# A change to a kernel

A Trainium2 kernel in raw Bass. Each change is traced through the code before it is run; then its result is given, and at the end why.

## The inputs

From the reference program:

~~~python
kernel_name = 'mk_cond_seq_d2_seqx_r4_b43e31'
~~~

The reference program's inputs, by name, type and shape:

~~~text
x: float32 [32, 256, 256]
cond_1024: float32 [32, 256]
L0_cond_w_norm1: float32 [256]
L0_cond_t1_w1: float32 [256, 256]
L0_cond_t1_b1: float32 [256]
L0_cond_t1_w2: float32 [256, 512]
L0_cond_t1_b2: float32 [512]
L0_cond_w_norm2: float32 [256]
L0_cond_t2_w1: float32 [256, 256]
L0_cond_t2_b1: float32 [256]
L0_cond_t2_w2: float32 [256, 512]
L0_cond_t2_b2: float32 [512]
L0_cond_wq: float32 [256, 256]
L0_cond_bq: float32 [256]
L0_cond_wk: float32 [256, 256]
L0_cond_bk: float32 [256]
L0_cond_wv: float32 [256, 256]
L0_cond_bv: float32 [256]
L0_cond_wo: float32 [256, 256]
L0_cond_bo: float32 [256]
L0_cond_w_gate: float32 [256, 1024]
L0_cond_w_up: float32 [256, 1024]
L0_cond_w_down: float32 [1024, 256]
L1_cond_ln_g: float32 [256]
L1_cond_ln_b: float32 [256]
L1_cond_Wg: float32 [256, 256]
L1_cond_bg: float32 [256]
L1_cond_Wb: float32 [256, 256]
L1_cond_bb: float32 [256]
L1_cond_Wqkv: float32 [768, 256]
L1_cond_bqkv: float32 [768]
L1_cond_Wp: float32 [256, 256]
L1_cond_bp: float32 [256]
L1_cond_W1: float32 [1024, 256]
L1_cond_b1: float32 [1024]
L1_cond_W2: float32 [256, 1024]
L1_cond_b2: float32 [256]
~~~

## The kernel

This version passes the check below. Parts that the changes do not touch are left out, as marked.

~~~python
from contextlib import ExitStack
import numpy as np
import concourse.bass as bass
from concourse import mybir
ALU = mybir.AluOpType
ACT = mybir.ActivationFunctionType
AX_X = mybir.AxisListType.X
F32 = mybir.dt.float32
F32R = mybir.dt.float32r
P = 128
B = 32
S = 256
D = 256
H = 16
HD = D // H
FF = 1024
KT = D // P
TT = S // P
FT = FF // P
PAIRS = FT // 2
# ... lines 21 to 23 left out
WCOLS = KT * 1024
EPS = 1e-5
RING = 3
FIRST_LOOPED, LAST_LOOPED = 3, 30
# ... lines 28 to 50 left out
class Events:
    def __init__(self, sem, layer):
# ... lines 53 to 55 left out
        self.gs_loaded = sem(f"gs_loaded{layer}")
        self.stack0 = sem(f"stack0{layer}")
        self.stack1 = sem(f"stack1{layer}")
        self.rows0 = sem(f"rows0{layer}")
        self.rows1 = sem(f"rows1{layer}")
        self.swapped = sem(f"swapped{layer}")
        self.s_made = sem(f"s_made{layer}")
        self.maxed = sem(f"maxed{layer}")
        self.t_made = sem(f"t_made{layer}")
        self.exped = sem(f"exped{layer}")
        self.pv_made = sem(f"pv_made{layer}")
        self.o_taken = sem(f"o_taken{layer}")
        self.o_turned = sem(f"o_turned{layer}")
        self.o_normed = sem(f"o_normed{layer}")
        self.a_turned = sem(f"a_turned{layer}")
        self.a_high = sem(f"a_high{layer}")
        self.a_low = sem(f"a_low{layer}")
        self.out_made = sem(f"out_made{layer}")
        self.res_added = sem(f"res_added{layer}")
        self.msA = sem(f"msA{layer}")
        self.rstdA = sem(f"rstdA{layer}")
        self.scaledA = sem(f"scaledA{layer}")
        self.turnedA = sem(f"turnedA{layer}")
        self.affineA = sem(f"affineA{layer}")
        self.highA = sem(f"highA{layer}")
        self.lowA = sem(f"lowA{layer}")
        self.msB = sem(f"msB{layer}")
        self.rstdB = sem(f"rstdB{layer}")
        self.scaledB = sem(f"scaledB{layer}")
        self.turnedB = sem(f"turnedB{layer}")
        self.affineB = sem(f"affineB{layer}")
        self.highB = sem(f"highB{layer}")
        self.lowB = sem(f"lowB{layer}")
        self.qk_made = sem(f"qk_made{layer}")
        self.qk_biased = sem(f"qk_biased{layer}")
        self.coss = sem(f"coss{layer}")
        self.sins = sem(f"sins{layer}")
        self.roped = sem(f"roped{layer}")
        self.qk_high = sem(f"qk_high{layer}")
        self.qk_low = sem(f"qk_low{layer}")
        self.v_made = sem(f"v_made{layer}")
        self.v_taken = sem(f"v_taken{layer}")
        self.m_turned = sem(f"m_turned{layer}")
        self.m_taken = sem(f"m_taken{layer}")
        self.gate_made = sem(f"gate_made{layer}")
        self.up_made = sem(f"up_made{layer}")
        self.gelued = sem(f"gelued{layer}")
        self.multed = sem(f"multed{layer}")
        self.h_high = sem(f"h_high{layer}")
        self.h_low = sem(f"h_low{layer}")
        self.down_made = sem(f"down_made{layer}")
        self.ffn_added = sem(f"ffn_added{layer}")
        self.ffn_copied = sem(f"ffn_copied{layer}")
        self.shifted = sem(f"shifted{layer}")
        self.scaled_row = sem(f"scaled_row{layer}")
        self.finished = sem(f"finished{layer}")
        self.link = sem(f"link{layer}")
def build_program(nc, x, w_all, w_small, vecs, condT, rows, tables, out):
    mid = nc.dram_tensor("mid", (B, S, D), F32, kind="Internal").ap()
    gs_rows = nc.dram_tensor("gs_rows", (B, 2 * D), F32, kind="Internal").ap()
    with ExitStack() as ctx:
        def sb(name, shape, dt=F32):
            return ctx.enter_context(nc.sbuf_tensor(name, shape, dt))
        def sem(name):
            return ctx.enter_context(nc.semaphore(name))
        wh = [sb(f"wh{c}", [P, WCOLS], F32R) for c in range(4)]
        wl = [sb(f"wl{c}", [P, WCOLS], F32R) for c in range(4)]
# ... lines 123 to 129 left out
        hid_h = sb("hid_h", [P, FT, S], F32R)
        hid_l = sb("hid_l", [P, FT, S], F32R)
        probs = sb("probs", [P, 2, TT, 4, S])
        val = sb("val", [P, RING, TT, H, HD + 1])
        rope = sb("rope", [P, 2, S])
        x_in = sb("x_in", [P, TT, D])
        x_res = sb("x_res", [P, TT, D])
        x_mid = sb("x_mid", [P, TT, D])
        x_ffn = sb("x_ffn", [P, TT, D])
        xn = sb("xn", [P, TT, D])
        nf = sb("nf", [P, KT, S])
        nah, nal = sb("nah", [P, KT, S], F32R), sb("nal", [P, KT, S], F32R)
        nbh, nbl = sb("nbh", [P, KT, S], F32R), sb("nbl", [P, KT, S], F32R)
        qk = sb("qk", [P, KT, 2, S])
        qk_sw = sb("qk_sw", [P, 2, S])
        qk_hl = sb("qk_hl", [P, KT, 4, S], F32R)
        gated = sb("gated", [P, 2, 2, S])
        oT = sb("oT", [P, 4, S])
# ... lines 148 to 154 left out
        attn = xn
        xnA = [x_in, qk_sw]
# ... lines 157 to 164 left out
        mxT = sb("mxT", [8, 2, S], F32R)
        st6 = [sb("st6a", [P, TT, 6]), sb("st6b", [P, TT, 6])]
        mv = [sb("mva", [P, TT, 2]), sb("mvb", [P, TT, 2])]
        ms = [sb("msa", [P, TT]), sb("msb", [P, TT])]
        rstd = [sb("rstda", [P, TT]), sb("rstdb", [P, TT])]
        mhalf = sb("mhalf", [P, TT])
        zero = sb("zero", [P, TT])
# ... lines 172 to 177 stand in the diff
        vectors_in = sem("vectors_in")
        staged = [sem(f"chunk{c}_in") for c in range(4)]
# ... lines 180 to 195 left out
        ev = [Events(sem, 0), Events(sem, 1)]
        def at(b):
            return slice(b, b + 1) if isinstance(b, int) else bass.ds(b, 1)
        def act_of(b):
            return not isinstance(b, int) or 0 <= b < B
        def wait(eng, s, b, per, c):
            if isinstance(b, int):
                if b >= B:
                    b, c = B - 1, per
                if b * per + c > 0:
                    eng.wait_ge(s, b * per + c)
            elif per == 1:
                eng.wait_ge(s, b + c)
            else:
# ... lines 210 to 227 stand in the diff
            uses = USES[L]
            u = [x[0] for x in uses].index(name)
            return d_bank[(m * len(uses) + u) % 3]
        def wait_dense(eng, L, i, name):
            uses = USES[L]
            n = len(uses)
            u = [x[0] for x in uses].index(name)
            for back in range(1, 2 * n):
                k = u - 3 * back
                it, slot = k // n, k % n
# ... lines 238 to 244 stand in the diff
                wait(eng, s, b, per, c)
                return
# ... lines 247 to 253 stand in the diff
                    step(r + j, (FIRST_LOOPED + j) % RING)
            for i in range(LAST_LOOPED, last_iteration(L) + 1):
                step(i, i % RING)
        block = ctx.enter_context(nc.Block())
# ... lines 258 to 269 stand in the diff
            pe.wait_ge(consts, 3)
            pe.wait_ge(vectors_in, 16 * 5)
            for net in range(2):
                for m in range(KT):
                    for k in range(KT):
                        last = mm(bank[0][:, (net * 2 + m) * B:(net * 2 + m + 1) * B],
# ... lines 276 to 306 left out
            for L in range(2):
                n = ev[L]
                ah, al = wh[0], wl[0]
# ... lines 310 to 348 left out
                def o_turn(i, m, b, tt):
                    o = dense(L, i, m, f"o{tt}")
                    wait(pe, n.o_taken, b, 4, 4)
                    wait_dense(pe, L, i, f"o{tt}")
                    for g in range(4):
                        last = turn(o[:, g * P:(g + 1) * P], oT[:, g, tt * P:(tt + 1) * P])
                    last.then_inc(n.o_turned, 1)
                def x_turn(i, m, b, name, src, ready, per, made):
# ... lines 357 to 363 left out
                def project_qk(i, m, b, t):
# ... lines 365 to 374 left out
                def project_v(i, m, b):
# ... lines 376 to 382 left out
                def project_out(i, m, b):
# ... lines 384 to 387 left out
                    for tt in range(TT):
# ... lines 389 to 391 left out
                        last = mm(o[:, tt * D:(tt + 1) * D], ones_r[:, :], obias[:, L, :], start=False, stop=True,
                                  skip_group_check=True)
                    last.then_inc(n.out_made, 1)
                def max_turn(i, m, b, half):
# ... lines 396 to 402 left out
                def ffn_in(i, m, b, name, w_h, w_l, p, made):
                    o = dense(L, i, m, name)
                    if name == "G0":
                        wait(pe, n.highB, b, 1, 1)
                        wait(pe, n.lowB, b, 1, 1)
                    wait_dense(pe, L, i, name)
                    for f in range(2):
                        c = (2 * p + f) * P
# ... lines 411 to 427 stand in the diff
                        if act_of(i):
                            scores(i, r_s, h)
                        if act_of(i - 1):
# ... lines 431 to 469 stand in the diff
            V = nc.vector
            links = [0]
# ... lines 472 to 534 left out
            for L in range(2):
# ... lines 536 to 570 left out
                def scale_x(b, which, src, dst, ready, done):
# ... lines 572 to 579 left out
                def halves(b, hi, lo, ready, high, low, used):
                    wait(dve, ready, b, 2, 2)
                    used()
                    V.tensor_copy(hi[:, :, :], nf[:, :, :]).then_inc(high, 1)
                    wait(dve, high, b, 1, 1)
                    V.tensor_tensor(lo[:, :, :], nf[:, :, :], hi[:, :, :].bitcast(F32), ALU.subtract).then_inc(low, 1)
                def norm_o(i, m, b, tt):
# ... lines 587 to 598 left out
                def attn_low(i, m, b):
                    o = dense(L, i, m, "oT")
                    wait(dve, n.a_high, b, 1, 1)
                    wait(dve, n.out_made, b - 1, 1, 1)
                    V.tensor_tensor(atl[:, :, :], o[:, :].rearrange("p (t n) -> p t n", t=KT), ath[:, :, :].bitcast(F32),
                                    ALU.subtract).then_inc(n.a_low, 1)
                def add_res(i, m, b):
# ... lines 606 to 608 left out
                    if L == 0:
                        wait(dve, n.ffn_copied, b - 1, 1, 1)
                    else:
                        wait(dve, n.shifted, b - 1, 1, 1)
                    V.tensor_tensor(x_mid[:, :, :], o[:, :].rearrange("p (t n) -> p t n", t=TT), x_res[:, :, :],
                                    ALU.add).then_inc(n.res_added, 1)
                    wait(dve, n.res_added, b, 1, 1)
                def times_cos(b, t):
                    wait(dve, n.qk_biased, b, 4, 2 * t + 2)
                    wait(dve, n.swapped, b, 128, 64 * t + 64)
                    V.tensor_tensor(qk[:, t, :, :], qk[:, t, :, :], rope[:, 0:1, :].broadcast_to([P, 2, S]),
# ... lines 620 to 637 stand in the diff
                    wait(dve, n.up_made, b, 4, p + 1)
                    V.tensor_tensor(gated[:, p % 2, :, :], gated[:, p % 2, :, :], o[:, :].rearrange("p (t n) -> p t n", t=2),
                                    ALU.mult).then_inc(n.multed, 1)
                def hid_lower(b, p):
                    wait(dve, n.h_high, b, 4, p + 1)
                    V.tensor_tensor(hid_l[:, 2 * p:2 * p + 2, :], gated[:, p % 2, :, :], hid_h[:, 2 * p:2 * p + 2, :].bitcast(F32),
                                    ALU.subtract).then_inc(n.h_low, 1)
                def scale_row(b):
                    wait(dve, n.scaledB, b, 2, 2)
                    wait(dve, n.gs_loaded, b, 16, 16)
# ... lines 648 to 706 stand in the diff
            A = nc.scalar.activation
            act.wait_ge(vectors_in, 16 * 5)
# ... lines 709 to 719 left out
            for L in range(2):
# ... lines 721 to 733 left out
                def affine(i, m, b, name, which, made, done, free):
                    o = dense(L, i, m, name)
                    wait(act, made, b, 1, 1)
                    free()
                    for t in range(KT):
                        A(nf[:, t, :], o[:, t * S:(t + 1) * S], ACT.Identity, scale=mod[:, which, t, at(b)],
                          bias=mod[:, which + 1, t, at(b)]).then_inc(done, 1)
                def attn_high(i, m, b):
                    o = dense(L, i, m, "oT")
                    wait(act, n.a_turned, b, 1, 1)
                    wait(act, n.out_made, b - 1, 1, 1)
                    A(ath[:, :, :], o[:, :].rearrange("p (t n) -> p t n", t=KT), ACT.Copy).then_inc(n.a_high, 1)
# ... lines 746 to 756 stand in the diff
                          bias=vec[:, c:c + 1]).then_inc(n.qk_biased, 1)
                def qk_higher(b, t):
                    if L == 0:
                        wait(act, n.roped, b, 2, t + 1)
                    else:
                        wait(act, n.qk_biased, b, 4, 2 * t + 2)
                    wait(act, n.stack0 if t == 0 else n.stack1, b - 1, 96, 96)
                    A(qk_hl[:, t, 1:3, :], qk[:, t, :, :], ACT.Copy).then_inc(n.qk_high, 1)
                def take_m(i, m, b, half):
                    o = dense(L, i, m, "m" + "AB"[half])
                    wait(act, n.m_turned, b, 2, half + 1)
                    wait(act, n.rows0 if half == 0 else n.rows1, b - 1, 32, 32)
                    A(mxT[:, half, :], o[0:8, 0:S], ACT.Copy).then_inc(n.m_taken, 1)
                def take_v(i, m, b, r):
                    o = dense(L, i, m, "V")
                    wait(act, n.v_made, b, 1, 1)
                    wait(act, n.pv_made, b - RING, 4, 4)
                    A(val[:, r, :, :, 0:HD], o[:, :].rearrange("p (t h c) -> p t h c", t=TT, h=H),
                      ACT.Copy).then_inc(n.v_taken, 1)
                def gelu(i, m, b, p):
# ... lines 777 to 832 stand in the diff
            G = nc.gpsimd
            G.memset(ident[:, :], 0.0).then_inc(consts, 1)
            pool.wait_ge(consts, 2)
            G.affine_select(out=ident[:, :], in_=ident[:, :], compare_op=ALU.not_equal, fill=1.0, base=0,
                            pattern=[[-1, P]], channel_multiplier=1).then_inc(consts, 1)
            pool.wait_ge(presets, 2)
            for L in range(2):
                n = ev[L]
                def root(b, which, made, done, used, per):
                    wait(pool, made, b, 6, 6)
                    wait(pool, used, b - 1, per, per)
                    G.tensor_tensor(rstd[which][:, :], ms[which][:, :], mhalf[:, :], ALU.pow).then_inc(done, 1)
# ... lines 845 to 854 stand in the diff
                            wait(pool, n.gs_loaded, i - 2, 16, 16)
                            wait(pool, n.scaledB, i - 2, 2, 2)
                            wait(pool, n.stored, i - 3, 16, 16)
                            G.tensor_tensor(x_outs[1], x_mid[:, :, :], gs[:, 1:2, :].broadcast_to([P, TT, D]),
                                            ALU.add).then_inc(n.shifted, 1)
                            wait(pool, n.shifted, i - 2, 1, 1)
                            wait(pool, n.scaled_row, i - 2, 1, 1)
                            G.tensor_tensor(x_outs[1], x_outs[1], x_ffn[:, :, :], ALU.add).then_inc(n.finished, 1)
                    if L == 0:
# ... lines 864 to 869 stand in the diff
                            G.tensor_tensor(x_ffn[:, :, :], x_mid[:, :, :], zero[:, :].unsqueeze(2).broadcast_to([P, TT, D]),
                                            ALU.add).then_inc(n.ffn_copied, 1)
                run(pool, L, step)
        @block.sync
        def _(sp):
# ... lines 875 to 883 left out
            for L in range(2):
# ... lines 885 to 889 left out
                def load_x(b):
                    wait(sp, n.turnedA if L == 0 else n.scaledA, b - 1, 1 if L == 0 else 2, 1 if L == 0 else 2)
                    sp.dma_start(x_in[:, :, :], tokens(src, b)).then_inc(n.x_loaded, 16)
                def load_res(b):
                    wait(sp, n.res_added, b - 1, 1, 1)
                    sp.dma_start(x_res[:, :, :], tokens(src, b)).then_inc(n.res_loaded, 16)
                def load_gs(b):
                    wait(sp, n.finished, b - 1, 1, 1)
                    sp.dma_start(gs.rearrange("p a n -> p (a n)"),
# ... lines 899 to 906 stand in the diff
                    wait(sp, n.t_made, b - RING, H, H)
                    for par in range(2):
                        for piece, js in enumerate((slice(1, 3), slice(1, 4, 2), slice(0, 3, 2))):
                            p0 = 64 * par + HD * piece
                            sp.dma_start(stack[p0:p0 + HD, r, HALF * t:HALF * (t + 1), :, :].bitcast(F32),
                                         qk_hl[64 * par:64 * par + 64, t, js, :].bitcast(F32))\
                              .then_inc(n.stack0 if t == 0 else n.stack1, 16)
                def max_rows(b, r, half):
                    wait(sp, n.m_taken, b, 2, half + 1)
                    for par in range(2):
                        p0 = 64 * par + ROWS
                        sp.dma_start(stack[p0:p0 + 1, r, HALF * half:HALF * (half + 1), 0, :].bitcast(F32),
# ... lines 919 to 959 stand in the diff
                    for r in range(RING):
                        for par in range(2):
# ... lines 962 to 972 stand in the diff
def kernel(**inputs):
# ... lines 974 to 983 left out
    q1, k1, v1 = (qkv[:, :, j].reshape(D, D).T for j in range(3))
# ... lines 985 to 1021 left out
~~~

## The check

Each version is built for the chip and then run in the instruction-level simulator with its race detector on. The run must end, and the outputs must be finite and agree with the reference within bounds. A version can fail by a data race, a semaphore race, a deadlock, NaN or inf, wrong values, a read of memory that it has not written, or a refusal by the build. The simulator fills memory that was never written with NaN and refuses most reads of bytes that still belong to an earlier tile. The race detector takes semaphore waits and drains, with what follows from them, as order. Queue order serves between TensorE's matmuls and transposes, except in the row-tile case below; on another engine it does not order a compute instruction's write after an earlier compute instruction's read, whatever the distance. It also counts as data races, when nothing orders them, two engines on one PSUM bank and 32-partition quadrant, reads included; two matmuls from different row tiles of one tiling mode into one bank and quadrant; and two Pool instructions in which different Q7 cores both read or both write the same 16 partitions, the cores being counted from each operand's start partition. A wait on an engine's compute instruction covers its earlier compute instructions. Most reads of SBUF or PSUM bytes last written under another tensor's name are refused, padding included.

## Change 1, to the kernel above

~~~diff
--- before.py
+++ after.py
@@ -172,6 +172,7 @@
         turn_mark = sb("turn_mark", [P, 1])
         rc = sb("rc", [P, TT, H])
         x_outs = [x_ffn, gated[:, 1]]
+        swaps = [qk_sw[:, :, :], gated[:, 1]]
         gs = gated[:, 0]
         bank = [ctx.enter_context(nc.psum_tensor(f"bank{k}", [P, 512], F32)) for k in range(8)]
         s_bank, t_bank, o_bank, d_bank = bank[0:2], bank[2:4], bank[4], bank[5:8]
@@ -210,18 +211,19 @@
                 eng.wait_ge(s, b * per + c)
         def ring_uses(L):
             n = ev[L]
-            uses = [("o0", -2, n.o_normed, 2, 1), ("o1", -2, n.o_normed, 2, 2), ("TA", 1, n.affineA, 2, 2),
-                    ("oT", -2, n.a_low, 1, 1), ("q0", 1, n.qk_biased, 4, 2), ("out", -2, n.res_added, 1, 1),
-                    ("q1", 1, n.qk_biased, 4, 4)]
             if L == 0:
-                uses += [("TB", -2, n.affineB, 2, 2), ("dn", -3, n.ffn_added, 1, 1)]
-            uses += [("mA", 0, n.m_taken, 2, 1), ("V", 1, n.v_taken, 1, 1)]
-            if L == 0:
-                uses += [("G0", -2, n.gelued, 4, 1), ("U0", -2, n.multed, 4, 1)]
-            uses += [("mB", 0, n.m_taken, 2, 2)]
-            if L == 0:
-                for p in range(1, PAIRS):
-                    uses += [(f"G{p}", -2, n.gelued, 4, p + 1), (f"U{p}", -2, n.multed, 4, p + 1)]
+                uses = [("out", -2, n.res_added, 1, 1), ("d0", -3, n.ffn_added, 2, 1), ("q0", 1, n.qk_biased, 4, 2),
+                        ("q1", 1, n.qk_biased, 4, 4), ("TB", -2, n.affineB, 2, 2), ("d1", -3, n.ffn_added, 2, 2),
+                        ("mA", 0, n.m_taken, 2, 1), ("V", 1, n.v_taken, 1, 1), ("TA", 2, n.affineA, 2, 2),
+                        ("G0", -2, n.gelued, 4, 1), ("U0", -2, n.multed, 4, 1), ("mB", 0, n.m_taken, 2, 2),
+                        ("G1", -2, n.gelued, 4, 2), ("U1", -2, n.multed, 4, 2), ("o0", -1, n.o_normed, 2, 1),
+                        ("o1", -1, n.o_normed, 2, 2), ("G2", -2, n.gelued, 4, 3), ("U2", -2, n.multed, 4, 3),
+                        ("oT", -1, n.a_low, 1, 1), ("G3", -2, n.gelued, 4, 4), ("U3", -2, n.multed, 4, 4)]
+            else:
+                uses = [("q0", 1, n.qk_biased, 4, 2), ("o0", -2, n.o_normed, 2, 1), ("o1", -2, n.o_normed, 2, 2),
+                        ("q1", 1, n.qk_biased, 4, 4), ("oT", -2, n.a_low, 1, 1), ("V", 1, n.v_taken, 1, 1),
+                        ("out", -2, n.res_added, 1, 1), ("mA", 0, n.m_taken, 2, 1), ("TA", 2, n.affineA, 2, 2),
+                        ("mB", 0, n.m_taken, 2, 2)]
             return uses
         USES = [ring_uses(0), ring_uses(1)]
         def dense(L, i, m, name):
@@ -238,7 +240,7 @@
                 _, off, s, per, c = uses[slot]
                 b = i + it + off
                 if isinstance(i, int):
-                    if i + it < -1:
+                    if i + it < -2:
                         return
                     if not act_of(b):
                         continue
@@ -247,7 +249,7 @@
         def last_iteration(L):
             return 34 if L == 0 else 33
         def run(eng, L, step):
-            for i in range(-1, FIRST_LOOPED):
+            for i in range(-2, FIRST_LOOPED):
                 step(i, i % RING)
             with eng.Fori(FIRST_LOOPED, LAST_LOOPED - RING + 1, RING) as r:
                 for j in range(RING):
@@ -258,12 +260,12 @@
         @block.tensor
         def _(pe):
             mm = nc.tensor.matmul
-            def exact(o, pairs, start=True):
+            def exact(o, pairs, start=True, stop=True):
                 n = len(pairs)
                 for k, ((ah, al), (bh, bl)) in enumerate(pairs):
                     mm(o, ah, bh, start=start and k == 0, stop=False, skip_group_check=True)
                     mm(o, al, bh, start=False, stop=False, skip_group_check=True)
-                    last = mm(o, ah, bl, start=False, stop=k == n - 1, skip_group_check=True)
+                    last = mm(o, ah, bl, start=False, stop=stop and k == n - 1, skip_group_check=True)
                 return last
             def turn(o, a):
                 return mm(o, a, ident[:, :], start=True, stop=True, is_transpose=True)
@@ -411,17 +413,55 @@
                         last = exact(o[:, f * S:(f + 1) * S], [((w(w_h, k, c, c + P), w(w_l, k, c, c + P)),
                                                                (nbh[:, k, :], nbl[:, k, :])) for k in range(KT)])
                     last.then_inc(made, 1)
-                def ffn_out(i, m, b):
-                    o = dense(L, i, m, "dn")
-                    wait(pe, n.h_low, b, 4, 4)
-                    wait(pe, n.h_high, b, 4, 4)
-                    wait_dense(pe, L, i, "dn")
-                    for tt in range(TT):
-                        c = slice(tt * P, (tt + 1) * P)
-                        last = exact(o[:, tt * D:(tt + 1) * D], [((hid_h[:, k, c], hid_l[:, k, c]),
-                                                                 (wh[3][:, k * D:(k + 1) * D], wl[3][:, k * D:(k + 1) * D]))
-                                                                for k in range(FT)])
-                    last.then_inc(n.down_made, 1)
+                def ffn_out(i, m, b, tt, part):
+                    o = dense(L, i, m, f"d{tt}")
+                    if tt == 0 and part == 0:
+                        wait(pe, n.h_low, b, 4, 4)
+                        wait(pe, n.h_high, b, 4, 4)
+                    if part == 0:
+                        wait_dense(pe, L, i, f"d{tt}")
+                    c = slice(tt * P, (tt + 1) * P)
+                    for k in range(part * FT // 2, (part + 1) * FT // 2):
+                        last = exact(o[:, 0:D], [((hid_h[:, k, c], hid_l[:, k, c]),
+                                                  (wh[3][:, k * D:(k + 1) * D], wl[3][:, k * D:(k + 1) * D]))],
+                                     start=k == 0, stop=k == FT - 1)
+                    if part == 1:
+                        last.then_inc(n.down_made, 1)
+                def ffn_pair(i, m, p):
+                    if act_of(i - 2):
+                        ffn_in(i, m, i - 2, f"G{p}", wh[1], wl[1], p, n.gate_made)
+                        ffn_in(i, m, i - 2, f"U{p}", wh[2], wl[2], p, n.up_made)
+                def dense_work(i, m, h):
+                    if L == 0:
+                        if h == 0 and act_of(i - 2):
+                            project_out(i, m, i - 2)
+                        if h in (1, 3, 6, 8) and act_of(i - 3):
+                            ffn_out(i, m, i - 3, h // 6, h in (3, 8))
+                        if h in (2, 4) and act_of(i + 1):
+                            project_qk(i, m, i + 1, h // 4)
+                        if h == 5 and act_of(i - 2):
+                            x_turn(i, m, i - 2, "TB", xn, n.scaledB, TT, n.turnedB)
+                        if h == 9 and act_of(i):
+                            max_turn(i, m, i, 0)
+                        if h == 10 and act_of(i + 1):
+                            project_v(i, m, i + 1)
+                        if h == 13 and act_of(i + 2):
+                            x_turn(i, m, i + 2, "TA", xnA[L], n.scaledA, TT, n.turnedA)
+                    else:
+                        if h in (0, 3) and act_of(i + 1):
+                            project_qk(i, m, i + 1, h // 3)
+                        if h in (1, 2) and act_of(i - 2):
+                            o_turn(i, m, i - 2, h - 1)
+                        if h == 4 and act_of(i - 2):
+                            x_turn(i, m, i - 2, "oT", attn, n.o_normed, TT, n.a_turned)
+                        if h == 6 and act_of(i + 1):
+                            project_v(i, m, i + 1)
+                        if h == 7 and act_of(i - 2):
+                            project_out(i, m, i - 2)
+                        if h == 9 and act_of(i):
+                            max_turn(i, m, i, 0)
+                        if h == 11 and act_of(i + 2):
+                            x_turn(i, m, i + 2, "TA", xnA[L], n.scaledA, TT, n.turnedA)
                 def step(i, m):
                     r_s, r_t = m, (m - 1) % RING
                     for h in range(H):
@@ -431,39 +471,22 @@
                             scores_t(i - 1, r_t, h)
                             if h in (5, 9, 13):
                                 pv(i - 1, r_t, h // 4 - 1)
-                        if h == 0 and act_of(i - 2):
-                            o_turn(i, m, i - 2, 0)
-                        if h == 1 and act_of(i - 2):
-                            o_turn(i, m, i - 2, 1)
-                        if h == 2 and act_of(i + 1):
-                            x_turn(i, m, i + 1, "TA", xnA[L], n.scaledA, TT, n.turnedA)
-                        if h == 3 and act_of(i - 2):
-                            x_turn(i, m, i - 2, "oT", attn, n.o_normed, TT, n.a_turned)
-                        if h == 4 and act_of(i + 1):
-                            project_qk(i, m, i + 1, 0)
-                        if h == 5 and act_of(i - 2):
-                            project_out(i, m, i - 2)
-                        if h == 6 and act_of(i + 1):
-                            project_qk(i, m, i + 1, 1)
-                        if L == 0 and h == 8 and act_of(i - 2):
-                            x_turn(i, m, i - 2, "TB", xn, n.scaledB, TT, n.turnedB)
-                        if L == 0 and h == 8 and act_of(i - 3):
-                            ffn_out(i, m, i - 3)
-                        if h == 9 and act_of(i):
-                            max_turn(i, m, i, 0)
-                        if h == 12 and act_of(i + 1):
-                            project_v(i, m, i + 1)
-                    if L == 0 and act_of(i - 2):
-                        ffn_in(i, m, i - 2, "G0", wh[1], wl[1], 0, n.gate_made)
-                        ffn_in(i, m, i - 2, "U0", wh[2], wl[2], 0, n.up_made)
+                        dense_work(i, m, h)
+                    if L == 0:
+                        ffn_pair(i, m, 0)
                     if act_of(i):
                         max_turn(i, m, i, 1)
                     if act_of(i - 1):
                         pv(i - 1, r_t, 3)
-                    if L == 0 and act_of(i - 2):
-                        for p in range(1, PAIRS):
-                            ffn_in(i, m, i - 2, f"G{p}", wh[1], wl[1], p, n.gate_made)
-                            ffn_in(i, m, i - 2, f"U{p}", wh[2], wl[2], p, n.up_made)
+                    if L == 0:
+                        ffn_pair(i, m, 1)
+                        if act_of(i - 1):
+                            o_turn(i, m, i - 1, 0)
+                            o_turn(i, m, i - 1, 1)
+                        ffn_pair(i, m, 2)
+                        if act_of(i - 1):
+                            x_turn(i, m, i - 1, "oT", attn, n.o_normed, TT, n.a_turned)
+                        ffn_pair(i, m, 3)
                 run(pe, L, step)
         @block.vector
         def _(dve):
@@ -620,18 +643,17 @@
                                     ALU.mult).then_inc(n.coss, 1)
                 def times_sin(b, t):
                     wait(dve, n.swapped, b, 128, 64 * t + 64)
-                    V.tensor_tensor(qk_sw[:, :, :], qk_sw[:, :, :], rope[:, 1:2, :].broadcast_to([P, 2, S]),
-                                    ALU.mult).then_inc(n.sins, 1)
+                    V.tensor_tensor(swaps[t], swaps[t], rope[:, 1:2, :].broadcast_to([P, 2, S]), ALU.mult).then_inc(n.sins, 1)
                 def qk_lower(b, t):
                     wait(dve, n.qk_high, b, 2, t + 1)
                     V.tensor_tensor(qk_hl[:, t, 0:4:3, :], qk[:, t, :, :], qk_hl[:, t, 1:3, :].bitcast(F32),
                                     ALU.subtract).then_inc(n.qk_low, 1)
-                def add_ffn(i, m, b):
-                    o = dense(L, i, m, "dn")
-                    wait(dve, n.down_made, b, 1, 1)
-                    wait(dve, n.ffn_copied, b, 1, 1)
-                    V.tensor_tensor(x_ffn[:, :, :], o[:, :].rearrange("p (t n) -> p t n", t=TT), x_ffn[:, :, :],
-                                    ALU.add).then_inc(n.ffn_added, 1)
+                def add_ffn(i, m, b, tt):
+                    o = dense(L, i, m, f"d{tt}")
+                    wait(dve, n.down_made, b, 2, tt + 1)
+                    if tt == 0:
+                        wait(dve, n.ffn_copied, b, 1, 1)
+                    V.tensor_tensor(x_ffn[:, tt, :], o[:, 0:D], x_ffn[:, tt, :], ALU.add).then_inc(n.ffn_added, 1)
                 def gate_up(i, m, b, p):
                     o = dense(L, i, m, f"U{p}")
                     wait(dve, n.gelued, b, 4, p + 1)
@@ -648,59 +670,77 @@
                     V.tensor_tensor(xn2[:, :, :], xn2[:, :, :], gs[:, 0:1, :].broadcast_to([P, TT, D]),
                                     ALU.mult).then_inc(n.scaled_row, 1)
                 xn2 = x_ffn
+                def input_halves(i):
+                    def used(b=i + 1):
+                        wait(dve, n.v_made, b, 1, 1)
+                    halves(i + 2, nah, nal, n.affineA, n.highA, n.lowA, used)
+                def ffn_mult(i, m, p):
+                    if act_of(i - 2):
+                        gate_up(i, m, i - 2, p)
+                        hid_lower(i - 2, p)
+                def more_of_layer1(i, m, h):
+                    if h == 1 and act_of(i - 2):
+                        add_res(i, m, i - 2)
+                        stats(i - 2, 1, x_mid, n.msB)
+                    if h == 3 and act_of(i - 2):
+                        wait(dve, n.a_turned, i - 2, 1, 1)
+                        scale_x(i - 2, 1, x_mid, xn, n.rstdB, n.scaledB)
+                    if h in (5, 9) and act_of(i - 3):
+                        add_ffn(i, m, i - 3, h // 6)
+                    if h in (6, 8) and act_of(i + 1):
+                        times_cos(i + 1, h // 8)
+                        times_sin(i + 1, h // 8)
+                    if h == 7 and act_of(i - 2):
+                        def usedb(b=i - 3):
+                            wait(dve, n.up_made, b, 4, 4)
+                        halves(i - 2, nbh, nbl, n.affineB, n.highB, n.lowB, usedb)
+                    if h in (10, 12) and act_of(i + 1):
+                        qk_lower(i + 1, h // 12)
+                    if h == 10 and act_of(i + 2):
+                        stats(i + 2, 0, x_in, n.msA)
+                    if h == 12 and act_of(i + 2):
+                        scale_x(i + 2, 0, x_in, xnA[L], n.rstdA, n.scaledA)
+                def more_of_layer2(i, m, h):
+                    if h in (1, 2) and act_of(i - 2):
+                        norm_o(i, m, i - 2, h - 1)
+                    if h in (3, 6) and act_of(i + 1):
+                        qk_lower(i + 1, h // 6)
+                    if h == 5 and act_of(i - 2):
+                        attn_low(i, m, i - 2)
+                    if h == 6 and act_of(i + 2):
+                        stats(i + 2, 0, x_in, n.msA)
+                    if h == 8 and act_of(i - 2):
+                        add_res(i, m, i - 2)
+                        stats(i - 2, 1, x_mid, n.msB)
+                    if h == 9 and act_of(i + 2):
+                        wait(dve, n.turnedA, i + 1, 1, 1)
+                        scale_x(i + 2, 0, x_in, xnA[L], n.rstdA, n.scaledA)
+                    if h == 11 and act_of(i - 2):
+                        wait(dve, n.finished, i - 3, 1, 1)
+                        scale_x(i - 2, 1, x_mid, xn2, n.rstdB, n.scaledB)
+                        scale_row(i - 2)
+                    if h == 12 and act_of(i + 2):
+                        input_halves(i)
                 def step(i, m):
                     for h in range(H):
                         if act_of(i):
                             maxima(i, h)
-                        if h == 0 and act_of(i + 1):
-                            stats(i + 1, 0, x_in, n.msA)
-                        if h == 1:
-                            if act_of(i - 2):
-                                norm_o(i, m, i - 2, 0)
-                            if act_of(i + 1):
-                                if L == 1:
-                                    wait(dve, n.turnedA, i, 1, 1)
-                                scale_x(i + 1, 0, x_in, xnA[L], n.rstdA, n.scaledA)
-                        if h == 2 and act_of(i - 2):
-                            norm_o(i, m, i - 2, 1)
-                        if h == 3 and act_of(i + 1):
-                            def used(b=i):
-                                wait(dve, n.v_made, b, 1, 1)
-                            halves(i + 1, nah, nal, n.affineA, n.highA, n.lowA, used)
-                        if h == 4 and act_of(i - 2):
-                            attn_low(i, m, i - 2)
-                        if h == 6:
-                            if act_of(i - 2):
-                                add_res(i, m, i - 2)
-                                stats(i - 2, 1, x_mid, n.msB)
-                        if h == 7 and act_of(i - 2):
-                            if L == 0:
-                                wait(dve, n.a_turned, i - 2, 1, 1)
-                                scale_x(i - 2, 1, x_mid, xn, n.rstdB, n.scaledB)
-                            else:
-                                wait(dve, n.finished, i - 3, 1, 1)
-                                scale_x(i - 2, 1, x_mid, xn2, n.rstdB, n.scaledB)
-                                scale_row(i - 2)
-                        if L == 0 and h == 9 and act_of(i - 3):
-                            add_ffn(i, m, i - 3)
-                        if L == 0 and h == 8 and act_of(i + 1):
-                            times_cos(i + 1, 0)
-                            times_sin(i + 1, 0)
-                        if L == 0 and h == 10 and act_of(i - 2):
-                            def usedb(b=i - 3):
-                                wait(dve, n.up_made, b, 4, 4)
-                            halves(i - 2, nbh, nbl, n.affineB, n.highB, n.lowB, usedb)
-                        if L == 0 and h == 12 and act_of(i + 1):
-                            times_cos(i + 1, 1)
-                            times_sin(i + 1, 1)
-                        if h == (12 if L == 0 else 8) and act_of(i + 1):
-                            qk_lower(i + 1, 0)
-                        if h == (15 if L == 0 else 10) and act_of(i + 1):
-                            qk_lower(i + 1, 1)
-                    if L == 0 and act_of(i - 2):
-                        for p in range(PAIRS):
-                            gate_up(i, m, i - 2, p)
-                            hid_lower(i - 2, p)
+                        if L == 0:
+                            more_of_layer1(i, m, h)
+                        else:
+                            more_of_layer2(i, m, h)
+                    if L == 0:
+                        if act_of(i + 2):
+                            input_halves(i)
+                        ffn_mult(i, m, 0)
+                        ffn_mult(i, m, 1)
+                        if act_of(i - 1):
+                            norm_o(i, m, i - 1, 0)
+                            norm_o(i, m, i - 1, 1)
+                        ffn_mult(i, m, 2)
+                        if act_of(i - 1):
+                            attn_low(i, m, i - 1)
+                        ffn_mult(i, m, 3)
                 run(dve, L, step)
         @block.scalar
         def _(act):
@@ -746,11 +786,9 @@
                 def qk_bias(i, m, b, t):
                     o = dense(L, i, m, f"q{t}")
                     wait(act, n.qk_made, b, 2, t + 1)
-                    if L == 0 and t == 0:
-                        wait(act, n.roped, b - 1, 2, 2)
                     wait(act, n.qk_low, b - 1, 2, t + 1)
                     if L == 0 and t == 1:
-                        wait(act, n.roped, b, 2, 1)
+                        wait(act, n.h_low, b - 4, 4, 4)
                     for q in range(2):
                         c = V_BQK[L] + 2 * t + q
                         A(qk[:, t, q, :], o[:, q * S:(q + 1) * S], ACT.Identity,
@@ -777,56 +815,79 @@
                     o = dense(L, i, m, f"G{p}")
                     wait(act, n.gate_made, b, 4, p + 1)
                     wait(act, n.h_low, b, 4, p - 1)
+                    if p == 1:
+                        wait(act, n.roped, b + 3, 2, 2)
                     A(gated[:, p % 2, :, :], o[:, :].rearrange("p (t n) -> p t n", t=2), ACT.Gelu).then_inc(n.gelued, 1)
                 def hid_higher(b, p):
                     wait(act, n.multed, b, 4, p + 1)
-                    wait(act, n.down_made, b - 1, 1, 1)
+                    wait(act, n.down_made, b - 1, 2, 2)
                     A(hid_h[:, 2 * p:2 * p + 2, :], gated[:, p % 2, :, :], ACT.Copy).then_inc(n.h_high, 1)
+                def input_affine(i, m):
+                    def free_a(b=i + 1):
+                        wait(act, n.lowA, b, 1, 1)
+                        if L == 0:
+                            wait(act, n.lowB, b - 3, 1, 1)
+                    affine(i, m, i + 2, "TA", 0 if L == 0 else 4, n.turnedA, n.affineA, free_a)
+                def more_of_layer1(i, m, h):
+                    if h in (3, 5) and act_of(i + 1):
+                        qk_bias(i, m, i + 1, h // 5)
+                    if h == 6 and act_of(i - 2):
+                        def free_b(b=i + 1):
+                            wait(act, n.lowA, b, 1, 1)
+                        affine(i, m, i - 2, "TB", 2, n.turnedB, n.affineB, free_b)
+                    if h in (9, 11) and act_of(i + 1):
+                        qk_higher(i + 1, h // 11)
+                    if h == 10 and act_of(i):
+                        take_m(i, m, i, 0)
+                    if h == 11 and act_of(i + 1):
+                        take_v(i, m, i + 1, (m + 1) % RING)
+                    if h == 14 and act_of(i + 2):
+                        input_affine(i, m)
+                def more_of_layer2(i, m, h):
+                    if h in (1, 4) and act_of(i + 1):
+                        qk_bias(i, m, i + 1, h // 4)
+                    if h in (2, 5) and act_of(i + 1):
+                        qk_higher(i + 1, h // 5)
+                    if h == 4 and act_of(i - 2):
+                        attn_high(i, m, i - 2)
+                    if h == 7 and act_of(i + 1):
+                        take_v(i, m, i + 1, (m + 1) % RING)
+                    if h == 10 and act_of(i):
+                        take_m(i, m, i, 0)
+                    if h == 11 and act_of(i + 2):
+                        input_affine(i, m)
+                def ffn_gelu(i, m, p):
+                    if act_of(i - 2):
+                        gelu(i, m, i - 2, p)
+                def ffn_high(i, p):
+                    if act_of(i - 2):
+                        hid_higher(i - 2, p)
                 def step(i, m):
                     for h in range(H):
                         if act_of(i - 1):
                             exps(i - 1, h)
                             if h in (6, 10, 14):
                                 take_o(i - 1, h // 4 - 1)
-                        if h == 2 and act_of(i + 1):
-                            def free_a(b=i):
-                                wait(act, n.lowA, b, 1, 1)
-                                if L == 0:
-                                    wait(act, n.lowB, b - 3, 1, 1)
-                            affine(i, m, i + 1, "TA", 0 if L == 0 else 4, n.turnedA, n.affineA, free_a)
-                        if h == 3 and act_of(i - 2):
-                            attn_high(i, m, i - 2)
-                        if h == 5 and act_of(i + 1):
-                            qk_bias(i, m, i + 1, 0)
-                        if h == (9 if L == 0 else 7) and act_of(i + 1):
-                            qk_bias(i, m, i + 1, 1)
-                        if L == 1 and h == 7 and act_of(i + 1):
-                            qk_higher(i + 1, 0)
-                        if L == 1 and h == 9 and act_of(i + 1):
-                            qk_higher(i + 1, 1)
-                        if L == 0 and h == 9 and act_of(i - 2):
-                            def free_b(b=i + 1):
-                                wait(act, n.lowA, b, 1, 1)
-                            affine(i, m, i - 2, "TB", 2, n.turnedB, n.affineB, free_b)
-                        if h == 10 and act_of(i):
-                            take_m(i, m, i, 0)
-                        if L == 0 and h == 12 and act_of(i + 1):
-                            qk_higher(i + 1, 0)
-                        if h == 13 and act_of(i + 1):
-                            take_v(i, m, i + 1, (m + 1) % RING)
-                        if L == 0 and h == 14 and act_of(i + 1):
-                            qk_higher(i + 1, 1)
-                    if L == 0 and act_of(i - 2):
-                        gelu(i, m, i - 2, 0)
+                        if L == 0:
+                            more_of_layer1(i, m, h)
+                        else:
+                            more_of_layer2(i, m, h)
+                    if L == 0:
+                        ffn_gelu(i, m, 0)
                     if act_of(i):
                         take_m(i, m, i, 1)
                     if act_of(i - 1):
                         take_o(i - 1, 3)
-                    if L == 0 and act_of(i - 2):
-                        for p in range(PAIRS):
-                            hid_higher(i - 2, p)
-                            if p + 1 < PAIRS:
-                                gelu(i, m, i - 2, p + 1)
+                    if L == 0:
+                        ffn_high(i, 0)
+                        ffn_gelu(i, m, 1)
+                        ffn_high(i, 1)
+                        ffn_gelu(i, m, 2)
+                        if act_of(i - 1):
+                            attn_high(i, m, i - 1)
+                        ffn_high(i, 2)
+                        ffn_gelu(i, m, 3)
+                        ffn_high(i, 3)
                 run(act, L, step)
         @block.gpsimd
         def _(pool):
@@ -845,10 +906,10 @@
                 def rope_sum(b, t):
                     wait(pool, n.coss, b, 2, t + 1)
                     wait(pool, n.sins, b, 2, t + 1)
-                    G.tensor_tensor(qk[:, t, :, :], qk[:, t, :, :], qk_sw[:, :, :], ALU.add).then_inc(n.roped, 1)
+                    G.tensor_tensor(qk[:, t, :, :], qk[:, t, :, :], swaps[t], ALU.add).then_inc(n.roped, 1)
                 def step(i, m):
-                    if act_of(i + 1):
-                        root(i + 1, 0, n.msA, n.rstdA, n.scaledA, 2)
+                    if L == 1 and act_of(i + 2):
+                        root(i + 2, 0, n.msA, n.rstdA, n.scaledA, 2)
                     if act_of(i - 2):
                         root(i - 2, 1, n.msB, n.rstdB, n.scaledB, 2)
                         if L == 1:
@@ -864,6 +925,8 @@
                         if act_of(i + 1):
                             rope_sum(i + 1, 0)
                             rope_sum(i + 1, 1)
+                        if act_of(i + 2):
+                            root(i + 2, 0, n.msA, n.rstdA, n.scaledA, 2)
                         if act_of(i - 2):
                             wait(pool, n.stored, i - 3, 16, 16)
                             wait(pool, n.res_added, i - 2, 1, 1)
@@ -899,8 +962,9 @@
                                  gs_rows[at(b), :].partition_broadcast(P)).then_inc(n.gs_loaded, 16)
                 def swap(b, t):
                     wait(sp, n.qk_biased, b, 4, 2 * t + 2)
+                    wait(sp, n.roped, b - 1, 2, t + 1)
                     for q in range(4):
-                        sp.dma_start(qk_sw[32 * q:32 * q + 32, :, :],
+                        sp.dma_start(swaps[t][32 * q:32 * q + 32, :, :],
                                      qk[32 * (q ^ 1):32 * (q ^ 1) + 32, t, :, :]).then_inc(n.swapped, 16)
                 def build_stack(b, r, t):
                     wait(sp, n.qk_low, b, 2, t + 1)
@@ -919,41 +983,42 @@
                                      mxT[HALF * par:HALF * (par + 1), half, :].bitcast(F32))\
                           .then_inc(n.rows0 if half == 0 else n.rows1, 16)
                 def store(b):
-                    wait(sp, n.ffn_added if L == 0 else n.finished, b, 1, 1)
+                    wait(sp, n.ffn_added if L == 0 else n.finished, b, 2 if L == 0 else 1, 2 if L == 0 else 1)
                     sp.dma_start(tokens(dst, b), x_outs[L][:, :, :]).then_inc(n.stored, 16)
                 def step(i, m):
-                    if act_of(i + 2):
-                        load_x(i + 2)
                     if L == 0:
-                        if act_of(i + 1):
-                            swap(i + 1, 0)
+                        if act_of(i + 2):
+                            load_x(i + 2)
                         if act_of(i - 1):
                             load_res(i - 1)
                         if act_of(i + 1):
+                            swap(i + 1, 0)
                             swap(i + 1, 1)
                         if act_of(i - 3):
                             store(i - 3)
+                        if act_of(i + 1):
+                            build_stack(i + 1, (m + 1) % RING, 0)
                         if act_of(i):
                             max_rows(i, m, 0)
                         if act_of(i + 1):
-                            build_stack(i + 1, (m + 1) % RING, 0)
                             build_stack(i + 1, (m + 1) % RING, 1)
                     else:
-                        if act_of(i - 1):
-                            load_res(i - 1)
+                        if act_of(i + 2):
+                            load_x(i + 2)
+                        if act_of(i - 2):
+                            load_gs(i - 2)
                         if act_of(i + 1):
                             build_stack(i + 1, (m + 1) % RING, 0)
                             build_stack(i + 1, (m + 1) % RING, 1)
+                        if act_of(i - 1):
+                            load_res(i - 1)
+                        if act_of(i):
+                            max_rows(i, m, 0)
                         if act_of(i - 2):
                             store(i - 2)
-                        if act_of(i - 1):
-                            load_gs(i - 1)
-                        if act_of(i):
-                            max_rows(i, m, 0)
                     if act_of(i):
                         max_rows(i, m, 1)
                 if L == 0:
-                    load_x(0)
                     sp.wait_ge(split, 8)
                     sp.wait_ge(row_made, 1)
                     sp.wait_ge(consts, 3)
@@ -962,11 +1027,10 @@
                             p0 = 64 * par + ROWS
                             sp.dma_start(stack[p0:p0 + 1, r, :, 1, :].bitcast(F32), ones[0:SLOTS, :]).then_inc(ones_in, 16)
                 else:
-                    sp.wait_ge(ev[0].down_made, B)
+                    sp.wait_ge(ev[0].down_made, 2 * B)
                     sp.dma_start(stage2[:, :], w_all[4]).then_inc(staged2, 16)
                     sp.wait_ge(ev[0].stored, 16 * B)
                     sp.dma_start(bo_row, rows).then_inc(staged2, 16)
-                    load_x(0)
                 run(sp, L, step)
             sp.wait_ge(ev[1].stored, 16 * B)
     return nc
~~~

### Trace

1. The diff, in order.
   - `swaps = [qk_sw[:, :, :], gated[:, 1]]`: a second swap buffer, [P, 2, S].
   - `ring_uses`: new slot order on banks 5 to 7. Layer 1 has 21 uses, with `dn` split into `d0` and `d1`; layer 2 has 10.
   - `wait_dense` and `run`: iterations start at -2.
   - `exact`: a `stop` argument.
   - PE: `ffn_out` in halves, `dense_work`, `ffn_pair`; o_turn and oT move to i-1 in layer 1, TA to i+2.
   - DVE: `times_sin` on `swaps[t]`, `add_ffn` per tt, new step order.
   - ACT: `qk_bias` loses both `roped` waits and gains `h_low`; `gelu` gains a `roped` wait; new step order.
   - Pool: `rope_sum` on `swaps[t]`, root A at i+2.
   - SP: `swap` gains `wait(sp, n.roped, b - 1, 2, t + 1)`, new order, counts for `down_made` and `ffn_added` doubled.

2. Does the ring hold in layer 1? PE visits out(h0), d0(h1, h3), q0(h2), q1(h4), TB(h5), d1(h6, h8), mA, V, TA, then G0, U0, mB, G1, U1, o0, o1, G2, U2, oT, G3, U3. That is the listed order. Banks by index mod 3: d0 is 1, q0 is 2, q1 is 0, TB is 1, d1 is 2. The second half of d0 at h3 comes before TB takes bank 1. The second half of d1 at h8 comes before TA (index 8, bank 2). 21 is a multiple of 3, so the order continues over iterations. The ring order closes.

3. Does the split `ffn_out` accumulate rightly? `range(part * FT // 2, (part + 1) * FT // 2)` with FT = 8 gives 0..3 and 4..7; `h in (3, 8)` as a bool counts as 1. `start=k == 0` opens the group once. q0 opens another group between the halves, but in bank 2, and per the Trainium skill's PSUM page a first matmul clears only its own bank's bits. Both halves add into the same columns 0:D. `down_made` rises by 2 per b, and the readers use `2, tt + 1`, `2, 2` and `2 * B`. Consistent.

4. Is `gated[:, 1]` free when swap(b, 1) writes it? In iteration i, b = i+1. `wait(act, n.h_low, b - 4, 4, 4)` names i-3, whose p = 3 hid_lower was the last reader; h_low follows h_high and multed. swap(b, 1) waits `qk_biased` 4b+4, which comes after that wait. For b = 0..3 the count is at most 0 and no `gelu` has used the buffer. In the other direction, `gelu` p = 1 of i-2 waits `roped` at `b + 3` = i+1, count 2, so the pool's read is done. For i-2 = 31, `wait` clamps to B-1. Memory order on this buffer closes.

5. Is `qk_sw` free for swap(b, 0)? `roped` of b-1, count 1, is the pool's read of it. The removed `roped` wait in `qk_bias` t = 0 also guarded qk[:, 0]; `qk_low` of b-1 count 1 follows `qk_high`, which waits `roped`. That closes. In layer 2, scale_x writes qk_sw on DVE after qk_lower(31), which stands behind `qk_high` and so `roped`.

6. The other removed wait was `wait(act, n.roped, b, 2, 1)` for t = 1. It kept qk_bias(b, 1), and so swap(b, 1), behind rope_sum(b, 0), hence behind times_cos(b, 0), hence behind all four DMAs of swap(b, 0). What else did it order? Both swaps raise the one semaphore: `.then_inc(n.swapped, 16)`, four DMAs each, 64 per t. The reader of the first half is `wait(dve, n.swapped, b, 128, 64 * t + 64)` in times_cos and times_sin, with t = 0: 128b + 64.

7. First trip, layer 1, i = -1, b = 0. SP issues swap(0, 0) after `qk_biased` >= 2. swap(0, 1) then waits `qk_biased` >= 4 and `roped` of b-1 = -1, whose count -2 + 2 = 0 emits no wait. Nothing there asks for swap(0, 0)'s completion. qk_bias(0, 1) on ACT waits `qk_made` 2 and two skipped waits. PE's project_qk at h = 4 waits by `wait_dense` for the ring; the uses of bank 0 three and more back belong to out(i-2) and earlier, inactive here. No printed wait leads from swap(0, 0)'s DMAs to it.

8. So up to eight DMAs of 16 are in flight on `swapped`, and DVE waits for 64. Could queue order on SP save it? The Trainium skill's DMA page says completion is not FIFO per issuing engine, and that with two DMAs sharing one semaphore a wait can pass on the later one's early completions. For example, three DMAs of swap(0, 0) and one of swap(0, 1) give 64, while one 32-partition quarter of qk_sw has not landed. times_cos would also overwrite qk[:, 0] while that DMA still reads it.

9. Middle trip, i = 10, b = 11: wait value 1408 + 64 = 1472. swap(11, 1) needs `qk_biased` 48 and `roped` 22, the latter all of b = 10. qk_bias(11, 1) needs `h_low` of b = 7, `qk_low` of b = 10, and PE's q1. On DVE, times_cos(11, 0) comes at h = 6, after maxima(10, 6); PE's q1 at h = 4 and ACT's bias at h = 5 need only earlier DVE work such as res_added and maxima. Nothing orders swap(11, 1) behind swap(11, 0). The last trip, b = 31, is the same. The hidden body of project_qk runs on PE for the inputs and names no known wait on `swapped`. The final wait, 128b + 128, takes all increments and is sound. Across b, `qk_bias(b+1, 0)` follows qk_higher(b, 1) on ACT, behind roped(b, 1); that also closes.

10. Other places. Pool's root A(i+2) waits msA from DVE h = 10 and comes after rope_sum, whose inputs come at h = 6 and 8: no cycle. `store(i - 3)` waits ffn_added from h = 5 and 9; the pool's copy of i-2 waits `stored` of i-3: no cycle. `nf`: free_a waits lowA i+1 and lowB i-2, free_b waits lowA i+1: the users alternate. `load_gs` into gated[:, 0] stands behind `down_made` 2 * B. These hold.

11. Weighing: the one fault found is the shared `swapped` semaphore, whose half-way wait can be met by increments of either swap from the first active block. The data hazard on qk_sw and qk[:, 0] follows from that same wait, so the semaphore report should come first. The forecast is a semaphore race.

Verdict before the run: it fails with a semaphore race (chance of passing: 8 in 100).

### Result

The version failed with a semaphore race.

~~~text
SemaphoreRace: DVE (I-5747) waits for semaphore $134 swapped0 >= 64, which can be met by SP (I-10536) (incremented it to 16), SP (I-10537) (incremented it to 32), SP (I-10538) (incremented it to 48), SP (I-10539) (incremented it to 64) and also by SP (I-10541) (incremented it to 80), SP (I-10542) (incremented it to 96), SP (I-10543) (incremented it to 112), SP (I-10544) (incremented it to 128): on hardware the wait may pass after either.
~~~

## Trying a fix

Steps 6 to 8 found it: I-5747 is likely times_cos(0, 0) waiting for `swapped0` >= 64; 10536 to 10539 are swap(0, 0), 10541 to 10544 swap(0, 1). SP must wait for the first four before issuing the rest; this needs no new semaphore. No other printed place shows the slip.

~~~diff
--- before.py
+++ after.py
@@ -964,4 +964,6 @@
                     wait(sp, n.qk_biased, b, 4, 2 * t + 2)
                     wait(sp, n.roped, b - 1, 2, t + 1)
+                    if t == 1:
+                        wait(sp, n.swapped, b, 128, 64)
                     for q in range(4):
                         sp.dma_start(swaps[t][32 * q:32 * q + 32, :, :],
~~~

SP now waits for 128b + 64 before swap(b, 1), so those increments come after the four that DVE counted. All earlier increments are in by then, since swap(b, 0) waits on `roped` of b - 1. The new wait needs only DMAs already issued, so it adds no cycle. The second buffer and the new order stay. What remains is a fault elsewhere in the large reordering, hidden by this early report. Chance of passing: 77 in 100.

The patched version passed the check.

The run confirms that holding swap(b, 1) behind swap(b, 0) removes the race; the patched version was not run on a chip. It cures the fault but adds more order than needed: the two swaps' DMAs no longer overlap, and later SP work waits too. The forecast's "SP must wait" is too strict: a semaphore of its own for each swap, with the waits counted to match, would also keep the second swap's increments out of the half-way count. The forecast's "since `swap(b, 0)` waits on `roped` of b - 1" is false: that wait asks only for rope_sum(b - 1, 0). `qk_biased` brings the rest, as in step 9.

## Why change 1 failed

Before the change, `wait(act, n.roped, b, 2, 1)` in `qk_bias(b, 1)` kept `qk_biased` below `4 * b + 4`, and so `swap(b, 1)` unissued, until the half-way waits had passed.

Among DMA increments such as these, an uncounted increment is safe only when ordered after the wait or after the increments it counted. The message and the Trainium skill's DMA page decide it. By that page a chip could be harmed too (this kernel was not run there). Each of these DMAs covers 32 partitions and so runs on all 16 DMA engines. Engines that have posted for both swaps can fill the count for engines that still owe the first, and DVE could read unfinished `qk_sw`.

The trace in hindsight. The trace's forecast was right, by the real cause. Step 6 decided it, by asking what the removed `roped` wait had ordered; steps 7 and 8 carried it to `b = 0` and the value 64, which the message repeats. Step 8's example of whole DMAs is not the form that the fault takes on a chip: an engine's increment lands only after its earlier writes, so a DMA of the second swap that is complete on all 16 engines implies that the first swap's DMAs are complete. The mix is of single engines' increments.

The result settles step 9's doubt about the left-out body of `project_qk` for `b = 0`: nothing there orders the second swap behind the first. For `b = 11`, value 1472, no message was printed.

The data hazard in steps 8 and 11 is the same fault seen in memory; the patched version does not have it. Its pass also bears out the buffer chains of steps 4 and 5 as far as the simulator reaches.

To carry over. When a change gives two DMA groups separate buffers and drops the wait that kept the second group behind the first, check every partial-count wait on a semaphore the groups still share.
